# A change to a kernel

A Trainium2 kernel in raw Bass. Each change is traced through the code before it is run; then its result is given, and at the end why.

## The inputs

The reference program's inputs, by name, type and shape:

~~~text
L0_attn_x: float32 [4, 1024, 128]
L0_attn_Wq: float32 [128, 128]
L0_attn_bq: float32 [128]
L0_attn_Wk: float32 [128, 128]
L0_attn_bk: float32 [128]
L0_attn_Wv: float32 [128, 128]
L0_attn_bv: float32 [128]
L0_attn_Wo: float32 [128, 128]
L0_attn_bo: float32 [128]
L0_attn_rel_key: float32 [256, 8]
L0_ffn_w1_w: float32 [512, 128]
L0_ffn_w1_s: float32 [512]
L0_ffn_w2_w: float32 [512, 128]
L0_ffn_w2_s: float32 [512]
L0_ffn_h1_w: float32 [512, 512]
L0_ffn_h1_s: float32 [512]
L0_ffn_h2_w: float32 [512, 512]
L0_ffn_h2_s: float32 [512]
L0_ffn_w3_w: float32 [128, 512]
L0_ffn_w3_s: float32 [128]
~~~

## The kernel

This version passes the check below. Parts that the changes do not touch are left out, as marked.

~~~python
import concourse.bass as bass
from concourse import mybir
from contextlib import ExitStack
F32 = mybir.dt.float32
F32R = mybir.dt.float32r
BF16 = mybir.dt.bfloat16
ALU = mybir.AluOpType
ACT = mybir.ActivationFunctionType
AX = mybir.AxisListType
B, S, E = 4, 1024, 128
HD, H = 8, 16
P = 256
HID = 512
TOK = B * S
BLK = 128
NB = S // BLK
HG = 4
UNITS = B * H // HG
# ... lines 19 to 21 left out
EPS = 1e-5
SCALE = float(HD) ** -0.5
MASKED = -1.0e30
GROUPS = [(0,), (1, 7), (2, 6), (3, 5), (4,)]
NG = len(GROUPS)
STEPS = NG * HG
RCH = 16
CHUNKS = 2 * BLK // RCH
HALF = CHUNKS // 2
QB = HG * NB
BG = H // HG
UNIT_QK = PARTS * HD * HG * S
# ... lines 34 to 40 stand in the diff
def ap(handle, offset, dims):
    return bass.AP(handle, offset, dims)
def wait_alone(eng, sem, value, passed):
    eng.wait_ge(sem, value)
    eng.sem_inc(passed, 1)
def turns(eng, n, body):
    body(0, True)
    with eng.Fori(1, n) as i:
        body(i, False)
def attention_ffn(nc, x, Wq, bq, Wk, bk, Wv, bv, Wo, bo, rel, w1, s1, w2, s2, h1, sh1, h2, sh2, w3, s3, out):
    with ExitStack() as ctx:
        ctx.enter_context(nc.allow_non_contiguous_dma(reason="small parameters"))
        build(nc, ctx, x, Wq, bq, Wk, bk, Wv, bv, Wo, bo, rel, w1, s1, w2, s2, h1, sh1, h2, sh2, w3, s3, out)
def build(nc, ctx, x, Wq, bq, Wk, bk, Wv, bv, Wo, bo, rel, w1, s1, w2, s2, h1, sh1, h2, sh2, w3, s3, out):
    def sb(name, shape, dt=F32, where=ctx):
        return where.enter_context(nc.sbuf_tensor(name, shape, dt))
    def ps(name, shape, where=ctx):
        return where.enter_context(nc.psum_tensor(name, shape, F32))
    def sem(name):
        return ctx.enter_context(nc.semaphore(name))
# ... lines 61 to 63 left out
    v_dram = nc.dram_tensor("v_dram", [B, BG, 128, NB, HG, 32], F32, kind="Internal")
    g_dram = nc.dram_tensor("g_dram", [HD, PARTS, P], BF16, kind="Internal")
    gx_dram = nc.dram_tensor("gx_dram", [HD, 2], F32, kind="Internal")
    ident = sb("ident", [128, 128])
    rel_w = sb("rel_w", [KROWS, P + BLK], BF16)
    o_all = sb("o_all", [128, UNITS * NB * 32])
    one = ExitStack()
# ... lines 71 to 83 left out
    mv = sb("mv", [128, NB, 2], F32, one)
# ... lines 85 to 94 left out
    pone = ExitStack()
    p_tr, p_q, p_k, p_v = (ps(n, [128, S], pone) for n in ("p_tr", "p_q", "p_k", "p_v"))
# ... lines 97 to 116 left out
    LNS = 5
    PRT = 14
    with nc.Block() as block:
        @block.sync
        def _(sp):
            for dst, src in ((wq_sb[:, :], Wq), (wk_sb[:, :], Wk), (wv_sb[:, :], Wv),
# ... lines 123 to 127 left out
                sp.dma_start(dst, src).then_inc(s_par, 16)
            sp.dma_start(xin[:, :, :], ap(x.tensor, 0, [[E, 128], [128 * E, NB], [1, E]])).then_inc(s_xin, 16)
# ... lines 130 to 139 left out
            def batch(b, first):
                sp.wait_ge(s_xh, b + 1)
                nxt = (b + 1) % B
                sp.dma_start(xin[:, :, :], ap(x.tensor, nxt * (S * E), [[E, 128], [128 * E, NB], [1, E]])).then_inc(s_xin, 16)
                sp.wait_ge(s_vst, b + 1)
                for g in range(BG):
                    sp.dma_start(ap(v_dram, b * (128 * NB * H * 32) + g * (128 * NB * HG * 32),
                                    [[NB * HG * 32, 128], [HG * 32, NB], [1, HG * 32]]),
                                 v_st[:, :, g * HG:(g + 1) * HG, :].rearrange("p n h d -> p n (h d)")).then_inc(s_vout, 16)
                sp.wait_ge(s_part, b * PRT + 9)
                for g in range(BG):
                    rows = slice(g * HG * HD, (g + 1) * HG * HD)
                    for part in range(PARTS):
                        sp.dma_start(ap(q_dram, b * (BG * UNIT_QK) + g * UNIT_QK + part * (HD * HG * S),
                                        [[S, HG], [HG * S, HD], [1, S]]), q_parts[rows, part, :]).then_inc(s_qst, 16)
                        sp.dma_start(ap(k_dram, b * (BG * UNIT_QK) + g * UNIT_QK + part * (HG * S),
                                        [[S, HG], [PARTS * HG * S, HD], [1, S]]), k_parts[rows, part, :]).then_inc(s_kst, 16)
                sp.wait_ge(s_part, b * PRT + PRT)
                for g in range(BG):
                    sp.dma_start(ap(m_dram, b * (H * PARTS * S) + g * (HG * PARTS * S), [[S, HG], [HG * S, PARTS], [1, S]]),
                                 m_parts[g * HG:(g + 1) * HG, :, :]).then_inc(s_mst, 16)
            turns(sp, B, batch)
            sp.wait_ge(s_xin, 16 * (B + 1))
            sp.wait_ge(s_vout, 16 * (BG) * B)
            sp.wait_ge(s_qst, 16 * PARTS * BG * B)
            sp.wait_ge(s_kst, 16 * PARTS * BG * B)
            sp.wait_ge(s_mst, 16 * BG * B)
        @block.gpsimd
        def _(pool):
            def step(ins, n):
                ins.then_inc(s_pool, 1)
                pool.wait_ge(s_pool, n)
            step(nc.gpsimd.memset(rel_w[64:KROWS, :], 0.0), 1)
            step(nc.gpsimd.memset(ident[:, :], 0.0), 2)
            step(nc.gpsimd.memset(hmask[:, :], 1.0), 3)
            step(nc.gpsimd.memset(v_st[:, :, :, HD:32], 0.0), 4)
            step(nc.gpsimd.affine_select(out=ident[:, :], in_=ident[:, :], compare_op=ALU.not_equal, fill=1.0,
                                         base=0, pattern=[[-1, 128]], channel_multiplier=1), 5)
            step(nc.gpsimd.affine_select(out=hmask[:, :], in_=hmask[:, :], compare_op=ALU.is_ge, fill=0.0,
                                         base=0, pattern=[[-HD, H]], channel_multiplier=1), 6)
            step(nc.gpsimd.affine_select(out=hmask[:, :], in_=hmask[:, :], compare_op=ALU.is_ge, fill=0.0,
                                         base=HD - 1, pattern=[[HD, H]], channel_multiplier=-1), 7)
            step(nc.gpsimd.memset(v_st[:, :, :, HD:HD + 1], 1.0), 8)
        @block.vector
        def _(dve):
            dve.wait_ge(s_par, 8 * 16)
            nc.vector.tensor_tensor(kb_c[:, :], bk_c[:, :], r0_c[:, :], ALU.add).then_inc(s_gs, 1)
            nc.vector.tensor_scalar(rel_s[:, :], rel_t[:, :], rel_t[:, 0:1], None, ALU.subtract).then_inc(s_gs, 1)
# ... lines 188 to 192 left out
            nc.vector.tensor_tensor(rel_r[:, :], rel_s[:, :], rel_p[:, 0, :], ALU.subtract).then_inc(s_gs, 1)
# ... lines 194 to 196 left out
            nc.vector.tensor_tensor(rel_p[:, 2, :], rel_r[:, :], rel_p[:, 1, :], ALU.subtract).then_inc(s_gs, 1)
            dve.wait_ge(s_gld, 16)
            dve.wait_ge(s_pool, 8)
            def batch(b, first):
                def ln_wait(k):
                    dve.wait_ge(s_ln, b * LNS + k)
# ... lines 203 to 208 left out
                wait_alone(dve, s_ln, b * LNS + 1, s_alone)
# ... lines 210 to 213 left out
                nc.vector.tensor_scalar(var_e[:, :], mv[:, :, 1], EPS, None, ALU.add).then_inc(s_ln, 1)
                dve.wait_ge(s_std, b + 1)
                nc.vector.reciprocal(rstd[:, :], std[:, :]).then_inc(s_ln, 1)
                ln_wait(4)
                nc.vector.scalar_tensor_tensor(out=nmr[:, :], in0=mv[:, :, 0], scalar=-1.0, in1=rstd[:, :],
                                               op0=ALU.mult, op1=ALU.mult).then_inc(s_ln, 1)
# ... lines 220 to 263 left out
        def _(act):
            act.wait_ge(s_gs, 1)
            act.wait_ge(s_par, 8 * 16)
            def batch(b, first):
# ... lines 268 to 300 left out
        def _(pe):
            pe.wait_ge(s_par, 8 * 16)
            pe.wait_ge(s_pool, 8)
            def batch(b, first):
# ... lines 305 to 382 left out
        for j, col, _ in tile_cols(g):
# ... lines 384 to 392 left out
    with nc.Block() as block:
        @block.sync
        def _(sp):
            def load_qk(u, p):
                sp.dma_start(q_sb[p][0:ROWS, :], ap(q_dram, u * UNIT_QK,
                             [[HG * S, PARTS * HD], [0, PARTS], [1, HG * S]])).then_inc(t_q[p], 16)
                sp.dma_start(q_sb[p][ROWS:ROWS + PARTS, :], ap(m_dram, u * (HG * PARTS * S),
                             [[HG * S, PARTS], [1, HG * S]])).then_inc(t_q[p], 16)
                sp.dma_start(k_sb[p][0:ROWS, :], ap(k_dram, u * UNIT_QK,
                             [[0, PARTS], [HG * S, PARTS * HD], [1, HG * S]])).then_inc(t_k[p], 16)
            def load_v(u, p):
                sp.dma_start(v_sb[p][:, :, :], ap(v_dram, u * (128 * NB * HG * 32),
                             [[NB * HG * 32, 128], [HG * 32, NB], [1, HG * 32]])).then_inc(t_v[p], 16)
            sp.wait_ge(t_ones, 4)
            for p in range(2):
                load_qk(p, p)
                load_v(p, p)
            with sp.Fori(0, UNITS // 2 - 1) as i:
                for p in range(2):
                    sp.wait_ge(t_s, i * (2 * STEPS) + (p + 1) * STEPS)
                    load_qk(i * 2 + p + 2, p)
                    sp.wait_ge(t_pv, i * (2 * NG) + (p + 1) * NG)
                    load_v(i * 2 + p + 2, p)
        @block.gpsimd
        def _(pool):
# ... lines 418 to 422 left out
            def masks(n, buf, c):
                r = c * RCH
                wait_alone(pool, t_bev, n[0], t_alone)
                nc.gpsimd.affine_select(out=bias_q(buf, 2, c), in_=bias_q(buf, 0, c), compare_op=ALU.is_ge, fill=0.0,
                                        base=-1 - r, pattern=[[0, QB], [-1, RCH]], channel_multiplier=1).then_inc(t_far, 1)
                wait_alone(pool, t_far, n[1], t_alone)
                nc.gpsimd.affine_select(out=bias_q(buf, 0, c), in_=bias_q(buf, 0, c), compare_op=ALU.is_ge, fill=MASKED,
                                        base=r, pattern=[[0, QB], [1, RCH]], channel_multiplier=-1).then_inc(t_near, 1)
# ... lines 431 to 440 left out
        def _(pe):
# ... lines 442 to 454 left out
            def relative(before, p, c, first=False):
# ... lines 456 to 459 left out
                bank = p_b[c % 2]
# ... lines 461 to 484 left out
            def unit(u, p, last_unit):
                T0 = u * STEPS
                for s in range(HG, STEPS):
                    g, h = divmod(s, HG)
                    scores(T0 + s, p, s)
                    if g == 1 and h == 1:
                        pe.wait_ge(t_v[p], loads(u, p))
# ... lines 492 to 512 left out
            turn = [None]
            def loads(u, p):
# ... lines 515 to 526 left out
            with pe.Fori(1, UNITS // 2 - 1) as i:
                turn[0] = i
                for p in range(2):
                    unit(i * 2 + p, p, False)
            turn[0] = UNITS // 2 - 1
            unit(UNITS - 2, 0, False)
            unit(UNITS - 1, 1, True)
        @block.vector
        def _(dve):
            def add(T, p, s):
                g, h = divmod(s, HG)
                dve.wait_ge(t_s, T + 1)
                for j, col, n in tile_cols(g):
# ... lines 540 to 542 left out
                    cols = p_s[s % 2][:, col:col + nb * BLK].rearrange("p (k x) -> p k x", x=BLK)
                    last = nc.vector.tensor_tensor(cols, cols, term, ALU.add)
# ... lines 545 to 553 left out
            def unit(u, p, last_unit):
                for s in range(HG, STEPS):
                    add(u * STEPS + s, p, s)
# ... lines 557 to 559 left out
                if not last_unit:
                    ready(u + 1)
                    for s in range(HG):
                        add((u + 1) * STEPS + s, 1 - p, s)
                dve.wait_ge(t_otr, u + 1)
                o_t = p_o[:, :].rearrange("p (q d) -> p q d", d=32)
                nc.vector.reciprocal(o_rcp[:, :], o_t[:, :, HD]).then_inc(t_rcp, 1)
                dve.wait_ge(t_rcp, u + 1)
                dst = o_all[:, bass.ds(u * (QB * HD), QB * HD)]
                nc.vector.tensor_tensor(dst.rearrange("p (q d) -> p q d", d=HD), o_t[:, :, 0:HD],
                                        o_rcp[:, :].unsqueeze(2).broadcast_to([128, QB, HD]), ALU.mult).then_inc(t_o, 1)
# ... lines 571 to 574 left out
            for s in range(HG):
                add(s, 0, s)
            unit(0, 0, False)
            unit(1, 1, False)
            with dve.Fori(1, UNITS // 2 - 1) as i:
# ... lines 580 to 583 left out
        @block.scalar
        def _(act):
            def exps(u, p, s):
                g, h = divmod(s, HG)
                act.wait_ge(t_add, u * STEPS + s + 1)
                width = sum(n for _, _, n in tile_cols(g)) * BLK
                nc.scalar.activation(probs[(p + g) % 2][:, h, 0:width], p_s[s % 2][:, 0:width], ACT.Exp,
                                     scale=SCALE).then_inc(t_exp, 1)
            def copy_bank(n, buf, c):
                act.wait_ge(t_bmm, n)
                nc.scalar.activation(bias_q(buf, 1, c), p_b[c % 2][:, :].rearrange("p (r q) -> p q r", q=QB),
                                     ACT.Copy).then_inc(t_beva, 1)
            def unit(u, p, last_unit):
# ... lines 597 to 611 left out
                nc.scalar.activation(o_raw[:, :], p_o[:, :], ACT.Copy).then_inc(t_oraw, 1)
# ... lines 613 to 616 left out
                copy_bank(c + 1, 0, c)
            for s in range(HG):
                exps(0, 0, s)
            unit(0, 0, False)
            unit(1, 1, False)
            with act.Fori(1, UNITS // 2 - 1) as i:
                for p in range(2):
                    unit(i * 2 + p, p, False)
            unit(UNITS - 2, 0, False)
            unit(UNITS - 1, 1, True)
    ptwo.close()
    two.close()
# ... lines 629 to 932 stand in the diff
def kernel(**inputs):
    import numpy as _np
    import concourse.bacc as _bacc
    from concourse import mybir as _mybir
    from concourse.bass_utils import run_bass_kernel_spmd as _run
    nc = _bacc.Bacc("TRN2", target_bir_lowering=False, num_devices=1)
    arrays, args = {}, []
    for name in _INS:
        a = _np.ascontiguousarray(inputs[name])
        arrays[f"in_{name}_dram"] = a
        args.append(nc.dram_tensor(f"in_{name}_dram", a.shape, _mybir.dt.from_np(a.dtype), kind="ExternalInput").ap())
    args.append(nc.dram_tensor("out_dram", (B, S, E), _mybir.dt.float32, kind="ExternalOutput").ap())
# ... lines 945 to 947 left out
~~~

## The check

Each version is built for the chip and then run in the instruction-level simulator with its race detector on. The run must end, and the outputs must be finite and agree with the reference within bounds. A version can fail by a data race, a semaphore race, a deadlock, NaN or inf, wrong values, a read of memory that it has not written, or a refusal by the build. The simulator fills memory that was never written with NaN and refuses most reads of bytes that still belong to an earlier tile.

## Change 1, to the kernel above

~~~diff
--- before.py
+++ after.py
@@ -34,7 +34,9 @@
 KINDS = 3
 BIASCOLS = QB * KINDS * BLK
 FC = 512
-NFC = TOK // FC
+NC = S // FC
+NT = FC // 128
+NZ = 4
 HC = HID // 128
 def is_first(u):
     return isinstance(u, int) and u == 0
@@ -629,304 +631,411 @@
     stage3(nc, ctx, sb, ps, sem, ident, o_all, x, Wo, bo, w1, s1, w2, s2, h1, sh1, h2, sh2, w3, s3, out)
 def stage3(nc, ctx, sb, ps, sem, ident, o_all, x, Wo, bo, w1, s1, w2, s2, h1, sh1, h2, sh2, w3, s3, out):
     wo_sb = sb("wo_sb", [128, 128])
-    bo_b = sb("bo_b", [128, NB, 128])
+    bo_b = sb("bo_b", [128, NC * NT, 128])
     s1_c, s2_c, sh1_c, sh2_c = (sb(n, [128, HC]) for n in ("s1_c", "s2_c", "sh1_c", "sh2_c"))
     s3_c = sb("s3_c", [128, 1])
     WEIGHTS = [("w1", w1, HC, E), ("w2", w2, HC, E), ("h1", h1, HC, HID), ("h2", h2, HC, HID), ("w3", w3, 1, HID)]
-    wnat = [sb(f"{n}_nat", [128, rows, cols]) for n, _, rows, cols in WEIGHTS]
     whi = [sb(f"{n}_hi", [128, cols // 128, rows * 128], F32R) for n, _, rows, cols in WEIGHTS]
     wlo = [sb(f"{n}_lo", [128, cols // 128, rows * 128], F32R) for n, _, rows, cols in WEIGHTS]
     x1_all = sb("x1_all", [128, TOK])
-    x1T_hi = sb("x1T_hi", [128, TOK], F32R)
-    x1T_lo = sb("x1T_lo", [128, TOK], F32R)
-    big = ExitStack()
-    xres = sb("xres", [128, NB, 128], F32, big)
-    o_cur = sb("o_cur", [128, NB, 128], F32, big)
-    oT = sb("oT", [128, S], F32, big)
-    y = sb("y", [128, NB, 128], F32, big)
-    x1c = sb("x1c", [128, NB, 128], F32, big)
-    st3 = sb("st3", [128, NB, 6], F32, big)
-    mv3 = sb("mv3", [128, NB, 2], F32, big)
-    ve3, sd3, rs3, nm3 = (sb(n, [128, NB], F32, big) for n in ("ve3", "sd3", "rs3", "nm3"))
-    pb = ExitStack()
-    p_w = [ps(f"p_w{k}", [128, 512], pb) for k in range(4)]
-    p_a = ps("p_a", [128, S], pb)
-    p_y = ps("p_y", [128, S], pb)
+    x1T_hi = sb("x1T_hi", [128, S], F32R)
+    x1T_lo = sb("x1T_lo", [128, S], F32R)
+    act_f = [sb(f"act_f{k}", [128, HC, FC]) for k in range(NC)]
+    xres = sb("xres", [128, NB, 128])
+    o_cur = sb("o_cur", [128, NB, 128])
+    oT = sb("oT", [128, S])
+    y = sb("y", [128, NB, 128])
+    zT = sb("zT", [128, S])
+    res = sb("res", [128, NB, 128])
+    st3, st4 = (sb(n, [128, NB, 6]) for n in ("st3", "st4"))
+    mv3, mv4 = (sb(n, [128, NB, 2]) for n in ("mv3", "mv4"))
+    ve3, sd3, rs3, nm3, ve4, sd4, rs4 = (sb(n, [128, NB]) for n in ("ve3", "sd3", "rs3", "nm3", "ve4", "sd4", "rs4"))
+    nat = ExitStack()
+    wnat = [sb(f"{n}_nat", [128, rows, cols], F32, nat) for n, _, rows, cols in WEIGHTS]
+    nat.close()
+    hid_hi = [[sb(f"hid{k}_{l}_hi", [128, HC, FC], F32R) for l in range(2)] for k in range(NC)]
+    hid_lo = [[sb(f"hid{k}_{l}_lo", [128, HC, FC], F32R) for l in range(2)] for k in range(NC)]
+    p_z = [ps(f"p_z{k}", [128, FC]) for k in range(NZ)]
+    p_pre = [ps(f"p_pre{k}", [128, FC]) for k in range(NC)]
+    p_post = [ps(f"p_post{k}", [128, FC]) for k in range(NC)]
     a_alone = sem("a_alone")
-    a_ld = sem("a_ld")
+    a_small = sem("a_small")
+    a_wl = [sem(f"a_wl{n}") for n in range(len(WEIGHTS))]
     a_w = sem("a_w")
     a_whi, a_wlo = sem("a_whi"), sem("a_wlo")
-    a_x = sem("a_x")
-    a_oc = sem("a_oc")
-    a_tr = sem("a_tr")
-    a_oT = sem("a_oT")
-    a_y = sem("a_y")
-    a_ln = sem("a_ln")
-    a_sd = sem("a_sd")
-    a_keep = sem("a_keep")
-    a_xtr = sem("a_xtr")
-    a_hi, a_lo = sem("a_hi"), sem("a_lo")
-    LNS = 14
-    wbanks = []
-    for w, (_, _, rows, cols) in enumerate(WEIGHTS):
-        for k in range(cols // 128):
-            wbanks.append((w, k, rows))
+    r_x = sem("r_x")
+    r_oc = sem("r_oc")
+    r_otr, r_oT = sem("r_otr"), sem("r_oT")
+    r_y = sem("r_y")
+    r_dv = sem("r_dv")
+    r_sd = sem("r_sd")
+    r_xtr, r_hi, r_lo = sem("r_xtr"), sem("r_hi"), sem("r_lo")
+    f_z = sem("f_z")
+    f_act = sem("f_act")
+    f_mul = sem("f_mul")
+    f_hi, f_lo = sem("f_hi"), sem("f_lo")
+    w_zT, w_tr, w_dv, w_sd, w_out = sem("w_zT"), sem("w_tr"), sem("w_dv"), sem("w_sd"), sem("w_out")
+    PRE, POST = 15, 6
+    ACTS = 3 * HC * NC
+    ZT = NC * (2 * HC + 2 * HC + 1)
+    TILES = [(0, k, w, o) for k in range(NC) for o in range(HC) for w in range(2)]
+    TILES += [(l, k, l + 1, o) for l in (1, 2) for k in range(NC) for o in range(HC)]
+    TILES += [(3, k, 4, 0) for k in range(NC)]
+    assert len(TILES) == ZT
+    def split_of(l, k, o):
+        return (l * NC + k) * HC + o
+    def reader(idx):
+        l, k, w, o = TILES[idx]
+        if l == 3:
+            return w_zT, NC, k
+        if l == 0 and w == 1:
+            return f_mul, NC * HC, k * HC + o
+        return f_act, ACTS, split_of(l, k, o)
+    wbanks = [(w, k, rows) for w, (_, _, rows, cols) in enumerate(WEIGHTS) for k in range(cols // 128)]
     with nc.Block() as block:
         @block.sync
         def _(sp):
-            loads = [(wo_sb[:, :], Wo), (bo_b[:, :, :], ap(bo.tensor, 0, [[0, 128], [0, NB], [1, 128]])),
-                     (s3_c[:, :], s3.rearrange("(p a) -> p a", a=1))]
-            loads += [(d[:, :], ap(v.tensor, 0, [[1, 128], [128, HC]]))
-                      for d, v in ((s1_c, s1), (s2_c, s2), (sh1_c, sh1), (sh2_c, sh2))]
-            loads += [(d[:, :, :], v.rearrange("(r p) c -> p r c", p=128)) for d, (_, v, _, _) in zip(wnat, WEIGHTS)]
-            for dst, src in loads:
-                sp.dma_start(dst, src).then_inc(a_ld, 16)
-            def batch(b, first):
-                if not first:
-                    sp.wait_ge(a_ln, b * LNS)
-                sp.dma_start(xres[:, :, :], ap(x.tensor, b * (S * E), [[E, 128], [128 * E, NB], [1, E]])).then_inc(a_x, 16)
-            turns(sp, B, batch)
+            def weight(n):
+                sp.dma_start(wnat[n][:, :, :], WEIGHTS[n][1].rearrange("(r p) c -> p r c", p=128)).then_inc(a_wl[n], 16)
+            weight(0)
+            weight(1)
+            for dst, src in [(wo_sb[:, :], Wo), (bo_b[:, :, :], ap(bo.tensor, 0, [[0, 128], [0, NB], [1, 128]])),
+                             (s3_c[:, :], s3.rearrange("(p a) -> p a", a=1))] + \
+                    [(d[:, :], ap(v.tensor, 0, [[1, 128], [128, HC]]))
+                     for d, v in ((s1_c, s1), (s2_c, s2), (sh1_c, sh1), (sh2_c, sh2))]:
+                sp.dma_start(dst, src).then_inc(a_small, 16)
+            def tokens(n):
+                sp.dma_start(xres[:, :, :], ap(x.tensor, n * (S * E), [[E, 128], [128 * E, NB], [1, E]])).then_inc(r_x, 16)
+            def store(n):
+                sp.wait_ge(w_dv, n * POST + POST)
+                sp.dma_start(ap(out.tensor, n * (S * E), [[E, 128], [128 * E, NB], [1, E]]),
+                             res[:, :, :]).then_inc(w_out, 16)
+            tokens(0)
+            for n in range(2, len(WEIGHTS)):
+                weight(n)
+            sp.wait_ge(r_dv, 9)
+            tokens(1)
+            def turn(n):
+                sp.wait_ge(r_dv, n * PRE + 9)
+                tokens(n + 1)
+                store(n - 1)
+            with sp.Fori(1, B - 1) as n:
+                turn(n)
+            store(B - 2)
+            store(B - 1)
+            sp.wait_ge(w_out, 16 * B)
+        @block.gpsimd
+        def _(pool):
+            def gather(n, first):
+                if not first:
+                    pool.wait_ge(r_otr, n * NC)
+                src = o_all[:, bass.ds(n * (NB * 128), NB * 128)].rearrange("p (g n d) -> p n g d", g=BG, n=NB)
+                nc.gpsimd.tensor_copy(o_cur[:, :, :].rearrange("p n (g d) -> p n g d", g=BG), src).then_inc(r_oc, 1)
+            turns(pool, B, gather)
         @block.tensor
         def _(pe):
-            pe.wait_ge(a_ld, 12 * 16)
-            for n, (w, k, rows) in enumerate(wbanks):
-                if n >= 4:
-                    pe.wait_ge(a_whi, n - 3)
-                    pe.wait_ge(a_wlo, n - 3)
+            def weight_bank(i):
+                w, k, rows = wbanks[i]
+                if k == 0:
+                    pe.wait_ge(a_wl[w], 16)
+                if i >= NZ:
+                    pe.wait_ge(a_whi, i - NZ + 1)
+                    pe.wait_ge(a_wlo, i - NZ + 1)
                 for r in range(rows):
-                    last = nc.tensor.transpose(p_w[n % 4][:, r * 128:(r + 1) * 128],
+                    last = nc.tensor.transpose(p_z[i % NZ][:, r * 128:(r + 1) * 128],
                                                wnat[w][:, r, k * 128:(k + 1) * 128], ident[:, :])
                 last.then_inc(a_w, 1)
-            def batch(b, first):
-                pe.wait_ge(a_oc, b + 1)
-                if not first:
-                    pe.wait_ge(a_lo, b)
-                for t in range(NB):
-                    last = nc.tensor.transpose(p_a[:, t * 128:(t + 1) * 128], o_cur[:, t, :], ident[:, :])
-                last.then_inc(a_tr, 1)
-                pe.wait_ge(a_oT, b + 1)
-                for t in range(NB):
-                    last = nc.tensor.matmul(p_y[:, t * 128:(t + 1) * 128], oT[:, t * 128:(t + 1) * 128], wo_sb[:, :],
-                                            start=True, stop=True)
-                last.then_inc(a_y, 1)
-                pe.wait_ge(a_ln, b * LNS + 14)
-                for t in range(NB):
-                    last = nc.tensor.transpose(p_a[:, t * 128:(t + 1) * 128], y[:, t, :], ident[:, :])
-                last.then_inc(a_xtr, 1)
-            turns(pe, B, batch)
+            def transposes(dst, src, t0):
+                for t in range(NT):
+                    last = nc.tensor.transpose(dst[:, t * 128:(t + 1) * 128], src(t0 + t), ident[:, :])
+                return last
+            def pre_outputs(n, first):
+                pe.wait_ge(r_oc, n + 1)
+                if not first:
+                    pe.wait_ge(r_lo, n * NC)
+                for k in range(NC):
+                    transposes(p_pre[k], lambda t: o_cur[:, t, :], k * NT).then_inc(r_otr, 1)
+            def pre_project(n):
+                for k in range(NC):
+                    pe.wait_ge(r_oT, n * NC + k + 1)
+                    for t in range(NT):
+                        c = (k * NT + t) * 128
+                        last = nc.tensor.matmul(p_pre[k][:, t * 128:(t + 1) * 128], oT[:, c:c + 128], wo_sb[:, :],
+                                                start=True, stop=True)
+                    last.then_inc(r_y, 1)
+            def pre_hidden(n):
+                pe.wait_ge(r_dv, n * PRE + PRE)
+                for k in range(NC):
+                    transposes(p_pre[k], lambda t: y[:, t, :], k * NT).then_inc(r_xtr, 1)
+            def post_transpose(n, first):
+                for k in range(NC):
+                    pe.wait_ge(w_zT, n * NC + k + 1)
+                    if k == 0 and not first:
+                        pe.wait_ge(w_dv, n * POST)
+                    transposes(p_post[k], lambda t: zT[:, t * 128:(t + 1) * 128], k * NT).then_inc(w_tr, 1)
+            def layer(n, l, k, first):
+                if l == 0:
+                    if k == 0:
+                        pe.wait_ge(r_lo, n * NC + NC)
+                    hi, lo = [x1T_hi[:, k * FC:(k + 1) * FC]], [x1T_lo[:, k * FC:(k + 1) * FC]]
+                else:
+                    pe.wait_ge(f_lo, n * ACTS + split_of(l - 1, k, HC - 1) + 1)
+                    hi, lo = ([t[k][(l + 1) % 2][:, j, :] for j in range(HC)] for t in (hid_hi, hid_lo))
+                for idx, (tl, tk, w, o) in enumerate(TILES):
+                    if (tl, tk) != (l, k):
+                        continue
+                    if idx >= NZ:
+                        s, per, place = reader(idx - NZ)
+                        pe.wait_ge(s, n * per + place + 1)
+                    elif not first:
+                        s, per, place = reader(max(i for i in range(ZT) if i % NZ == idx))
+                        pe.wait_ge(s, n * per + place + 1 - per)
+                    bank = p_z[idx % NZ]
+                    cols = slice(o * 128, (o + 1) * 128)
+                    for j in range(len(hi)):
+                        nc.tensor.matmul(bank[:, :], whi[w][:, j, cols], hi[j], start=(j == 0), stop=False)
+                        nc.tensor.matmul(bank[:, :], whi[w][:, j, cols], lo[j], start=False, stop=False)
+                        last = nc.tensor.matmul(bank[:, :], wlo[w][:, j, cols], hi[j], start=False,
+                                                stop=(j == len(hi) - 1))
+                    last.then_inc(f_z, 1)
+            pe.wait_ge(a_small, 7 * 16)
+            weight_bank(0)
+            weight_bank(1)
+            pre_outputs(0, True)
+            pre_project(0)
+            for i in range(2, len(wbanks)):
+                weight_bank(i)
+            pe.wait_ge(a_wlo, len(wbanks))
+            pre_hidden(0)
+            def turn(n, first, last):
+                if not last:
+                    pre_outputs(n + 1, False)
+                layer(n, 0, 0, first)
+                if not first:
+                    post_transpose(n - 1, isinstance(n, int) and n == 1)
+                if not last:
+                    pre_project(n + 1)
+                layer(n, 0, 1, first)
+                for l in (1, 2):
+                    for k in range(NC):
+                        layer(n, l, k, first)
+                if not last:
+                    pre_hidden(n + 1)
+                for k in range(NC):
+                    layer(n, 3, k, first)
+            turn(0, True, False)
+            turn(1, False, False)
+            with pe.Fori(2, B - 1) as n:
+                turn(n, False, False)
+            turn(B - 1, False, True)
+            post_transpose(B - 1, False)
         @block.scalar
         def _(act):
-            for n, (w, k, rows) in enumerate(wbanks):
-                act.wait_ge(a_w, n + 1)
-                nc.scalar.activation(whi[w][:, k, :], p_w[n % 4][:, 0:rows * 128], ACT.Copy).then_inc(a_whi, 1)
-            def batch(b, first):
-                if not first:
-                    act.wait_ge(a_tr, b)
-                src = o_all[:, bass.ds(b * (NB * 128), NB * 128)].rearrange("p (g n d) -> p n g d", g=BG, n=NB)
-                nc.scalar.activation(o_cur[:, :, :].rearrange("p n (g d) -> p n g d", g=BG), src,
-                                     ACT.Copy).then_inc(a_oc, 1)
-                act.wait_ge(a_tr, b + 1)
-                if not first:
-                    act.wait_ge(a_y, b)
-                nc.scalar.activation(oT[:, :], p_a[:, :], ACT.Copy).then_inc(a_oT, 1)
-                act.wait_ge(a_ln, b * LNS + 4)
-                nc.scalar.activation(sd3[:, :], ve3[:, :], ACT.Sqrt).then_inc(a_sd, 1)
-                act.wait_ge(a_ln, b * LNS + 8)
-                nc.scalar.activation(x1_all[:, bass.ds(b * S, S)], x1c[:, :, :].rearrange("p n e -> p (n e)"),
-                                     ACT.Copy).then_inc(a_keep, 1)
-                act.wait_ge(a_ln, b * LNS + 11)
-                nc.scalar.activation(sd3[:, :], ve3[:, :], ACT.Sqrt).then_inc(a_sd, 1)
-                act.wait_ge(a_xtr, b + 1)
-                nc.scalar.activation(x1T_hi[:, bass.ds(b * S, S)], p_a[:, :], ACT.Copy).then_inc(a_hi, 1)
-            turns(act, B, batch)
+            def weight_bank(i):
+                w, k, rows = wbanks[i]
+                act.wait_ge(a_w, i + 1)
+                nc.scalar.activation(whi[w][:, k, :], p_z[i % NZ][:, 0:rows * 128], ACT.Copy).then_inc(a_whi, 1)
+            def pre_oT(n, first):
+                if not first:
+                    act.wait_ge(r_y, n * NC)
+                for k in range(NC):
+                    act.wait_ge(r_otr, n * NC + k + 1)
+                    nc.scalar.activation(oT[:, k * FC:(k + 1) * FC], p_pre[k][:, :], ACT.Copy).then_inc(r_oT, 1)
+            def pre_root(n, which):
+                act.wait_ge(r_dv, n * PRE + (5, 12)[which])
+                nc.scalar.activation(sd3[:, :], ve3[:, :], ACT.Sqrt).then_inc(r_sd, 1)
+            def pre_hi(n, first):
+                if not first:
+                    act.wait_ge(f_z, (n - 1) * ZT + 2 * HC * NC)
+                for k in range(NC):
+                    act.wait_ge(r_xtr, n * NC + k + 1)
+                    nc.scalar.activation(x1T_hi[:, k * FC:(k + 1) * FC], p_pre[k][:, :], ACT.Copy).then_inc(r_hi, 1)
+            def activations(n, l, k, first):
+                fn, sc = ((ACT.Silu, s1_c), (ACT.Gelu, sh1_c), (ACT.Gelu, sh2_c))[l]
+                if l == 0 and not first:
+                    act.wait_ge(f_lo, n * ACTS + split_of(2, k, HC - 1) + 1 - ACTS)
+                for idx, (tl, tk, w, o) in enumerate(TILES):
+                    if (tl, tk) == (l, k) and not (l == 0 and w == 1):
+                        act.wait_ge(f_z, n * ZT + idx + 1)
+                        nc.scalar.activation(act_f[k][:, o, :], p_z[idx % NZ][:, :], fn,
+                                             scale=sc[:, o:o + 1]).then_inc(f_act, 1)
+            def outputs(n, first):
+                if not first:
+                    act.wait_ge(w_tr, n * NC)
+                for k in range(NC):
+                    idx = ZT - NC + k
+                    act.wait_ge(f_z, n * ZT + idx + 1)
+                    nc.scalar.activation(zT[:, k * FC:(k + 1) * FC], p_z[idx % NZ][:, :], ACT.Copy,
+                                         scale=s3_c[:, 0:1]).then_inc(w_zT, 1)
+            def post_root(n):
+                act.wait_ge(w_dv, n * POST + 3)
+                nc.scalar.activation(sd4[:, :], ve4[:, :], ACT.Sqrt).then_inc(w_sd, 1)
+            act.wait_ge(a_small, 7 * 16)
+            weight_bank(0)
+            weight_bank(1)
+            pre_oT(0, True)
+            pre_root(0, 0)
+            for i in range(2, 6):
+                weight_bank(i)
+            pre_root(0, 1)
+            for i in range(6, len(wbanks)):
+                weight_bank(i)
+            pre_hi(0, True)
+            def turn(n, first, last):
+                activations(n, 0, 0, first)
+                if not last:
+                    pre_oT(n + 1, False)
+                activations(n, 0, 1, first)
+                if not last:
+                    pre_root(n + 1, 0)
+                if not first:
+                    post_root(n - 1)
+                activations(n, 1, 0, first)
+                activations(n, 1, 1, first)
+                if not last:
+                    pre_root(n + 1, 1)
+                activations(n, 2, 0, first)
+                activations(n, 2, 1, first)
+                if not last:
+                    pre_hi(n + 1, False)
+                outputs(n, first)
+            turn(0, True, False)
+            with act.Fori(1, B - 1) as n:
+                turn(n, False, False)
+            turn(B - 1, False, True)
+            post_root(B - 1)
         @block.vector
         def _(dve):
-            for n, (w, k, rows) in enumerate(wbanks):
-                dve.wait_ge(a_whi, n + 1)
-                nc.vector.tensor_tensor(wlo[w][:, k, :], p_w[n % 4][:, 0:rows * 128],
+            def weight_bank(i):
+                w, k, rows = wbanks[i]
+                dve.wait_ge(a_whi, i + 1)
+                nc.vector.tensor_tensor(wlo[w][:, k, :], p_z[i % NZ][:, 0:rows * 128],
                                         whi[w][:, k, :].bitcast(F32), ALU.subtract).then_inc(a_wlo, 1)
-            dve.wait_ge(a_ld, 12 * 16)
-            def batch(b, first):
-                def step(ins, k):
-                    ins.then_inc(a_ln, 1)
-                    dve.wait_ge(a_ln, b * LNS + k)
-                def norm(src, k, sd):
-                    for t in range(NB):
-                        last = nc.vector.bn_stats(st3[:, t, :], src[:, t, :])
-                    last.then_inc(a_ln, 1)
-                    wait_alone(dve, a_ln, b * LNS + k + 1, a_alone)
-                    for t in range(NB):
-                        last = nc.vector.bn_aggr(mv3[:, t, :], st3[:, t, :])
-                    step(last, k + 2)
-                    nc.vector.tensor_scalar(ve3[:, :], mv3[:, :, 1], EPS, None, ALU.add).then_inc(a_ln, 1)
-                    dve.wait_ge(a_sd, b * 2 + sd)
-                    step(nc.vector.reciprocal(rs3[:, :], sd3[:, :]), k + 4)
-                    step(nc.vector.scalar_tensor_tensor(out=nm3[:, :], in0=mv3[:, :, 0], scalar=-1.0, in1=rs3[:, :],
-                                                        op0=ALU.mult, op1=ALU.mult), k + 5)
-                dve.wait_ge(a_y, b + 1)
-                if not first:
-                    dve.wait_ge(a_xtr, b)
-                step(nc.vector.tensor_tensor(y[:, :, :], p_y[:, :].rearrange("p (n e) -> p n e", n=NB), bo_b[:, :, :],
-                                             ALU.add), 1)
-                norm(y, 1, 1)
+            def statistics(st, mv, ve, src, chain, base, k):
+                for t in range(NB):
+                    last = nc.vector.bn_stats(st[:, t, :], src(t))
+                last.then_inc(chain, 1)
+                wait_alone(dve, chain, base + k, a_alone)
+                for t in range(NB):
+                    last = nc.vector.bn_aggr(mv[:, t, :], st[:, t, :])
+                last.then_inc(chain, 1)
+                dve.wait_ge(chain, base + k + 1)
+                nc.vector.tensor_scalar(ve[:, :], mv[:, :, 1], EPS, None, ALU.add).then_inc(chain, 1)
+            def pre_step(ins, n, k):
+                ins.then_inc(r_dv, 1)
+                dve.wait_ge(r_dv, n * PRE + k)
+            def scale_shift(n, k):
+                pre_step(nc.vector.reciprocal(rs3[:, :], sd3[:, :]), n, k)
+                pre_step(nc.vector.scalar_tensor_tensor(out=nm3[:, :], in0=mv3[:, :, 0], scalar=-1.0, in1=rs3[:, :],
+                                                        op0=ALU.mult, op1=ALU.mult), n, k + 1)
+            def x1_rows(n):
+                return x1_all[:, bass.ds(n * S, S)].rearrange("p (t e) -> p t e", e=E)
+            def pre_y(n, first):
+                if not first:
+                    dve.wait_ge(r_xtr, n * NC)
+                for k in range(NC):
+                    dve.wait_ge(r_y, n * NC + k + 1)
+                    nc.vector.tensor_tensor(y[:, k * NT:(k + 1) * NT, :], p_pre[k][:, :].rearrange("p (t e) -> p t e", e=E),
+                                            bo_b[:, k * NT:(k + 1) * NT, :], ALU.add).then_inc(r_dv, 1)
+                dve.wait_ge(r_dv, n * PRE + 2)
+                statistics(st3, mv3, ve3, lambda t: y[:, t, :], r_dv, n * PRE, 3)
+            def pre_x1(n):
+                dve.wait_ge(r_sd, n * 2 + 1)
+                scale_shift(n, 6)
                 for t in range(NB):
                     last = nc.vector.tensor_scalar(y[:, t, :], y[:, t, :], rs3[:, t:t + 1], nm3[:, t:t + 1],
                                                    ALU.mult, ALU.add)
-                step(last, 7)
-                dve.wait_ge(a_x, b * 16 + 16)
-                if not first:
-                    dve.wait_ge(a_keep, b)
-                step(nc.vector.tensor_tensor(x1c[:, :, :], y[:, :, :], xres[:, :, :], ALU.add), 8)
-                norm(x1c, 8, 2)
+                pre_step(last, n, 8)
+                dve.wait_ge(r_x, n * 16 + 16)
+                pre_step(nc.vector.tensor_tensor(x1_rows(n), y[:, :, :], xres[:, :, :], ALU.add), n, 9)
+                statistics(st3, mv3, ve3, lambda t: x1_all[:, bass.ds(n * S + t * E, E)], r_dv, n * PRE, 10)
+            def pre_xh(n):
+                dve.wait_ge(r_sd, n * 2 + 2)
+                scale_shift(n, 13)
                 for t in range(NB):
-                    last = nc.vector.tensor_scalar(y[:, t, :], x1c[:, t, :], rs3[:, t:t + 1], nm3[:, t:t + 1],
-                                                   ALU.mult, ALU.add)
-                last.then_inc(a_ln, 1)
-                dve.wait_ge(a_hi, b + 1)
-                nc.vector.tensor_tensor(x1T_lo[:, bass.ds(b * S, S)], p_a[:, :],
-                                        x1T_hi[:, bass.ds(b * S, S)].bitcast(F32), ALU.subtract).then_inc(a_lo, 1)
-            turns(dve, B, batch)
-    pb.close()
-    big.close()
-    act_f = sb("act_f", [128, HC, FC])
-    prod = sb("prod", [128, HC, FC])
-    hid_hi = [sb(f"hid{k}_hi", [128, HC, FC], F32R) for k in range(2)]
-    hid_lo = [sb(f"hid{k}_lo", [128, HC, FC], F32R) for k in range(2)]
-    zT = sb("zT", [128, FC])
-    NT = FC // 128
-    st4 = sb("st4", [128, NT, 6])
-    mv4 = sb("mv4", [128, NT, 2])
-    ve4, sd4, rs4, nm4 = (sb(n, [128, NT]) for n in ("ve4", "sd4", "rs4", "nm4"))
-    yn = sb("yn", [128, NT, 128])
-    res = sb("res", [128, NT, 128])
-    p_z = [ps(f"p_z{k}", [128, FC]) for k in range(6)]
-    p_t = ps("p_t", [128, FC])
-    f_alone = sem("f_alone")
-    f_z = sem("f_z")
-    f_act = sem("f_act")
-    f_mul = sem("f_mul")
-    f_hi = sem("f_hi")
-    f_lo = sem("f_lo")
-    f_zT = sem("f_zT")
-    f_tr = sem("f_tr")
-    f_ln = sem("f_ln")
-    f_sd = sem("f_sd")
-    f_out = sem("f_out")
-    ZT = 4 * HC + 1
-    FLN = 6
-    with nc.Block() as block:
-        @block.sync
-        def _(sp):
-            def chunk(c, first):
-                sp.wait_ge(f_ln, c * FLN + FLN)
-                sp.dma_start(ap(out.tensor, c * (FC * E), [[E, 128], [128 * E, NT], [1, E]]),
-                             res[:, :, :]).then_inc(f_out, 16)
-            turns(sp, NFC, chunk)
-            sp.wait_ge(f_out, 16 * NFC)
-        @block.tensor
-        def _(pe):
-            def chunk(c, first):
-                def layer(tile, w, o, hi, lo):
-                    bank = p_z[tile % 6]
-                    cols = slice(o * 128, (o + 1) * 128)
-                    n = len(hi)
-                    for k in range(n):
-                        nc.tensor.matmul(bank[:, :], whi[w][:, k, cols], hi[k], start=(k == 0), stop=False)
-                        nc.tensor.matmul(bank[:, :], whi[w][:, k, cols], lo[k], start=False, stop=False)
-                        last = nc.tensor.matmul(bank[:, :], wlo[w][:, k, cols], hi[k], start=False, stop=(k == n - 1))
-                    last.then_inc(f_z, 1)
-                xin_hi, xin_lo = [x1T_hi[:, bass.ds(c * FC, FC)]], [x1T_lo[:, bass.ds(c * FC, FC)]]
+                    last = nc.vector.tensor_scalar(y[:, t, :], x1_all[:, bass.ds(n * S + t * E, E)], rs3[:, t:t + 1],
+                                                   nm3[:, t:t + 1], ALU.mult, ALU.add)
+                last.then_inc(r_dv, 1)
+            def pre_lo(n):
+                for k in range(NC):
+                    c = slice(k * FC, (k + 1) * FC)
+                    dve.wait_ge(r_hi, n * NC + k + 1)
+                    nc.vector.tensor_tensor(x1T_lo[:, c], p_pre[k][:, :], x1T_hi[:, c].bitcast(F32),
+                                            ALU.subtract).then_inc(r_lo, 1)
+            def post_statistics(n):
+                for k in range(NC):
+                    dve.wait_ge(w_tr, n * NC + k + 1)
+                statistics(st4, mv4, ve4, lambda t: p_post[t // NT][:, (t % NT) * 128:(t % NT + 1) * 128],
+                           w_dv, n * POST, 1)
+            def post_out(n, first):
+                dve.wait_ge(w_sd, n + 1)
+                nc.vector.reciprocal(rs4[:, :], sd4[:, :]).then_inc(w_dv, 1)
+                dve.wait_ge(w_dv, n * POST + 4)
+                if not first:
+                    dve.wait_ge(w_out, n * 16)
+                for t in range(NB):
+                    last = nc.vector.tensor_scalar(res[:, t, :], p_post[t // NT][:, (t % NT) * 128:(t % NT + 1) * 128],
+                                                   mv4[:, t, 0:1], rs4[:, t:t + 1], ALU.subtract, ALU.mult)
+                last.then_inc(w_dv, 1)
+                dve.wait_ge(w_dv, n * POST + 5)
+                nc.vector.tensor_tensor(res[:, :, :], res[:, :, :], x1_rows(n), ALU.add).then_inc(w_dv, 1)
+            def split(n, l, k, o):
+                src, place = act_f[k][:, o, :], split_of(l, k, o)
+                nc.vector.tensor_copy(hid_hi[k][l % 2][:, o, :], src).then_inc(f_hi, 1)
+                dve.wait_ge(f_hi, n * ACTS + place + 1)
+                nc.vector.tensor_tensor(hid_lo[k][l % 2][:, o, :], src, hid_hi[k][l % 2][:, o, :].bitcast(F32),
+                                        ALU.subtract).then_inc(f_lo, 1)
+            def gated(n, k):
                 for o in range(HC):
-                    for w in range(2):
-                        tile = 2 * o + w
-                        if tile == 4:
-                            if not first:
-                                pe.wait_ge(f_zT, c)
-                        if tile == 6:
-                            pe.wait_ge(f_act, c * (3 * HC) + 1)
-                        if tile == 7:
-                            pe.wait_ge(f_mul, c * HC + 1)
-                        layer(tile, w, o, xin_hi, xin_lo)
-                for l in range(2):
-                    pe.wait_ge(f_lo, c * (3 * HC) + (l + 1) * HC)
-                    hi, lo = ([t[l % 2][:, k, :] for k in range(HC)] for t in (hid_hi, hid_lo))
-                    for o in range(HC):
-                        layer((2 + l) * HC + o, 2 + l, o, hi, lo)
-                pe.wait_ge(f_lo, c * (3 * HC) + 3 * HC)
-                layer(4 * HC, 4, 0, *([t[0][:, k, :] for k in range(HC)] for t in (hid_hi, hid_lo)))
-                pe.wait_ge(f_zT, c + 1)
-                if not first:
-                    pe.wait_ge(f_ln, c * FLN)
-                for t in range(NT):
-                    last = nc.tensor.transpose(p_t[:, t * 128:(t + 1) * 128], zT[:, t * 128:(t + 1) * 128], ident[:, :])
-                last.then_inc(f_tr, 1)
-            turns(pe, NFC, chunk)
-        @block.scalar
-        def _(act):
-            def chunk(c, first):
+                    idx = TILES.index((0, k, 1, o))
+                    dve.wait_ge(f_z, n * ZT + idx + 1)
+                    dve.wait_ge(f_act, n * ACTS + split_of(0, k, o) + 1)
+                    nc.vector.scalar_tensor_tensor(out=act_f[k][:, o, :], in0=p_z[idx % NZ][:, :],
+                                                   scalar=s2_c[:, o:o + 1], in1=act_f[k][:, o, :],
+                                                   op0=ALU.mult, op1=ALU.mult).then_inc(f_mul, 1)
+                    dve.wait_ge(f_mul, n * (NC * HC) + k * HC + o + 1)
+                    split(n, 0, k, o)
+            def splits(n, l, k):
                 for o in range(HC):
-                    act.wait_ge(f_z, c * ZT + 2 * o + 1)
-                    if not first:
-                        act.wait_ge(f_lo, c * (3 * HC))
-                    nc.scalar.activation(act_f[:, o, :], p_z[(2 * o) % 6][:, :], ACT.Silu,
-                                         scale=s1_c[:, o:o + 1]).then_inc(f_act, 1)
-                for l, sc in ((0, sh1_c), (1, sh2_c)):
-                    for o in range(HC):
-                        tile = (2 + l) * HC + o
-                        act.wait_ge(f_z, c * ZT + tile + 1)
-                        nc.scalar.activation(act_f[:, o, :], p_z[tile % 6][:, :], ACT.Gelu,
-                                             scale=sc[:, o:o + 1]).then_inc(f_act, 1)
-                act.wait_ge(f_z, c * ZT + ZT)
-                nc.scalar.activation(zT[:, :], p_z[(4 * HC) % 6][:, :], ACT.Copy, scale=s3_c[:, 0:1]).then_inc(f_zT, 1)
-                act.wait_ge(f_ln, c * FLN + 3)
-                nc.scalar.activation(sd4[:, :], ve4[:, :], ACT.Sqrt).then_inc(f_sd, 1)
-            turns(act, NFC, chunk)
-        @block.vector
-        def _(dve):
-            def chunk(c, first):
-                def split(src, l, o, k):
-                    nc.vector.tensor_copy(hid_hi[l][:, o, :], src).then_inc(f_hi, 1)
-                    dve.wait_ge(f_hi, c * (3 * HC) + k + 1)
-                    nc.vector.tensor_tensor(hid_lo[l][:, o, :], src, hid_hi[l][:, o, :].bitcast(F32),
-                                            ALU.subtract).then_inc(f_lo, 1)
-                def step(ins, k):
-                    ins.then_inc(f_ln, 1)
-                    dve.wait_ge(f_ln, c * FLN + k)
-                if not first:
-                    dve.wait_ge(f_z, c * ZT)
-                for o in range(HC):
-                    dve.wait_ge(f_z, c * ZT + 2 * o + 2)
-                    dve.wait_ge(f_act, c * (3 * HC) + o + 1)
-                    nc.vector.scalar_tensor_tensor(out=prod[:, o, :], in0=p_z[(2 * o + 1) % 6][:, :],
-                                                   scalar=s2_c[:, o:o + 1], in1=act_f[:, o, :],
-                                                   op0=ALU.mult, op1=ALU.mult).then_inc(f_mul, 1)
-                    dve.wait_ge(f_mul, c * HC + o + 1)
-                    split(prod[:, o, :], 0, o, o)
-                for l in range(2):
-                    for o in range(HC):
-                        dve.wait_ge(f_act, c * (3 * HC) + (l + 1) * HC + o + 1)
-                        split(act_f[:, o, :], 1 - l, o, (l + 1) * HC + o)
-                dve.wait_ge(f_tr, c + 1)
-                for t in range(NT):
-                    last = nc.vector.bn_stats(st4[:, t, :], p_t[:, t * 128:(t + 1) * 128])
-                last.then_inc(f_ln, 1)
-                wait_alone(dve, f_ln, c * FLN + 1, f_alone)
-                for t in range(NT):
-                    last = nc.vector.bn_aggr(mv4[:, t, :], st4[:, t, :])
-                step(last, 2)
-                nc.vector.tensor_scalar(ve4[:, :], mv4[:, :, 1], EPS, None, ALU.add).then_inc(f_ln, 1)
-                dve.wait_ge(f_sd, c + 1)
-                step(nc.vector.reciprocal(rs4[:, :], sd4[:, :]), 4)
-                for t in range(NT):
-                    last = nc.vector.tensor_scalar(yn[:, t, :], p_t[:, t * 128:(t + 1) * 128], mv4[:, t, 0:1],
-                                                   rs4[:, t:t + 1], ALU.subtract, ALU.mult)
-                step(last, 5)
-                if not first:
-                    dve.wait_ge(f_out, c * 16)
-                nc.vector.tensor_tensor(res[:, :, :], yn[:, :, :],
-                                        x1_all[:, bass.ds(c * FC, FC)].rearrange("p (n e) -> p n e", n=NT),
-                                        ALU.add).then_inc(f_ln, 1)
-            turns(dve, NFC, chunk)
+                    dve.wait_ge(f_act, n * ACTS + split_of(l, k, o) + 1)
+                    split(n, l, k, o)
+            dve.wait_ge(a_small, 7 * 16)
+            weight_bank(0)
+            weight_bank(1)
+            pre_y(0, True)
+            pre_x1(0)
+            for i in range(2, 6):
+                weight_bank(i)
+            pre_xh(0)
+            for i in range(6, len(wbanks)):
+                weight_bank(i)
+            pre_lo(0)
+            def turn(n, first, last):
+                gated(n, 0)
+                if not last:
+                    pre_y(n + 1, False)
+                gated(n, 1)
+                if not first:
+                    post_statistics(n - 1)
+                splits(n, 1, 0)
+                if not last:
+                    pre_x1(n + 1)
+                if not first:
+                    post_out(n - 1, isinstance(n, int) and n == 1)
+                splits(n, 1, 1)
+                splits(n, 2, 0)
+                if not last:
+                    pre_xh(n + 1)
+                splits(n, 2, 1)
+                if not last:
+                    pre_lo(n + 1)
+            turn(0, True, False)
+            turn(1, False, False)
+            with dve.Fori(2, B - 1) as n:
+                turn(n, False, False)
+            turn(B - 1, False, True)
+            post_statistics(B - 1)
+            post_out(B - 1, False)
 _INS = ['L0_attn_x', 'L0_attn_Wq', 'L0_attn_bq', 'L0_attn_Wk', 'L0_attn_bk', 'L0_attn_Wv', 'L0_attn_bv', 'L0_attn_Wo',
         'L0_attn_bo', 'L0_attn_rel_key', 'L0_ffn_w1_w', 'L0_ffn_w1_s', 'L0_ffn_w2_w', 'L0_ffn_w2_s', 'L0_ffn_h1_w',
         'L0_ffn_h1_s', 'L0_ffn_h2_w', 'L0_ffn_h2_s', 'L0_ffn_w3_w', 'L0_ffn_w3_s']
~~~

### Trace

1. Diff, in order.
 - Constants: `NFC` goes; `NC=2`, `NT=4`, `NZ=4` come.
 - Buffers: `x1T_hi/lo` shrink to one batch. `act_f`, `zT`, `res` and statistics tiles move up. `wnat` sits in `nat`, closed before `hid_hi/hid_lo` are allocated.
 - PSUM: `p_z` 4, `p_pre` 2, `p_post` 2.
 - Semaphores: new `a_*`, `r_*`, `f_*`, `w_*` sets; `TILES` and `reader` give bank reuse.
 - Sync: per-weight semaphores, `tokens`, `store`. Pool: gathers `o_cur`. PE, ACT, DVE: one block in which batch n's FFN interleaves with preparation of n+1 and finishing of n-1.

2. Space. PSUM is 8 tiles of 2 KiB, exactly the 8 banks; the earlier stage's `ptwo.close()` precedes. SBUF in KiB: `o_all` 16, `whi`+`wlo` 44, `x1_all` 16, `x1T` 8, `act_f` 16, six 4 KiB tiles 24, `bo_b` 4, `hid` 64, small ones about 3. That is about 195 against roughly 208 usable on the Trainium skill's SBUF page, so more than 5 KiB is spare. `wnat` is 22 and lies under the 64 of `hid`.

3. Can a `hid` write land on `wnat` bytes still being read? The first `hid` write is `split` in DVE's `gated(0,0)`. DVE has by then passed `dve.wait_ge(a_whi, i + 1)` for i=13. ACT's increment 14 follows `act.wait_ge(a_w, 14)`, which fires after the last transpose reading `wnat`. The loads landed earlier through `a_wl[w]`. Every `hid` slice is written before `f_lo` lets PE read it. The handles are used in instructions emitted after `nat.close()`; the addresses are already fixed by the allocation, and no printed line rejects it.

4. Tile counts. l=0 gives idx 0-15, l=1 16-23, l=2 24-31, l=3 32-33, so `ZT`=34. PE calls layers in that order, so `f_z` numbering holds. Inside a batch, idx 4 waits reader(0): `f_act` at 24n+1; idx 7 waits reader(3): `f_mul` at 8n+2, place 1. Across batches, idx 0..3 wait for readers of 32, 33, 30, 31. With n=1: `w_zT`≥1, ≥2, `f_act`≥23, ≥24. These are the last users of banks 0,1,2,3. For n=0, `pe.wait_ge(a_wlo, 14)` frees the banks after the weight copies. Each `p_z` bank is handed over before its rewrite.

5. `hid` reuse. `split` with l=2 overwrites slot 0 read by layer 1. It waits `f_act` of (2,k,o), which waits `f_z` of layer 2, after layer 1; the Trainium skill's TensorE page says MATMULs complete in program order. Next batch's l=0 split waits `f_z` past 34n, after layer 3. l=1 slots likewise follow layer 2 of the old batch.

6. `act_f[k]`. Gelu of layer 1 overwrites gated data only after `f_z` of (1,k), and PE entered that layer after `f_lo` of (0,k,3). Silu of the next batch waits `f_lo` at 24n+split_of(2,k,3)+1-24: for n=1,k=0 that is 20, all of (2,0). Closed.

7. `r_dv` against `PRE`=15: y adds 1,2; statistics 3,4,5; reciprocal and shift 6,7; scaling 8; x1 9; statistics 10,11,12; scaling 13,14; xh 15. ACT roots wait 5 and 12; `tokens(n+1)` waits 9; `pre_hidden` waits 15. `w_dv`: 1,2,3, then 4,5,6, matching `POST`. Reads of `ve3`, `sd3`, `rs3` precede rewrites by `r_sd` or these values. `y` of n+1 is rewritten after `r_xtr` reaches (n+1)*2.

8. `p_pre`. Transposes of n+1 wait `r_lo` 2(n+1), after ACT's and DVE's reads. The projection into bank k waits `r_oT`, after ACT read bank k. `pre_hidden` waits `r_dv` 15, after the y adds. ACT's hi copy and DVE's lo subtraction of one bank are chained by `r_hi`. Could ACT and DVE meet in one bank? Only on different k.

9. `x1T`. `pre_hi(n+1)` waits `f_z` 34n+16, when both layer-0 halves of batch n are complete; `x1T_lo` follows via `r_hi`. PE's next layer 0 waits `r_lo` 2(n+1)+2 for its index. Closed.

10. `o_cur`, `oT`, `zT`, `p_post`. Pool waits `r_otr` 2n before overwriting `o_cur`; GpSimd touches only SBUF here. ACT waits `r_y` before `oT`, `w_tr` before `zT`. `post_transpose(0, True)` runs in turn 1 without a wait; later ones wait `w_dv` 6n for the prior `post_out`. DVE reads `p_post` after both `w_tr` counts.

11. Prologue deadlock? PE: banks 0,1, preparation, banks 2-13. ACT root 0 needs `r_dv` 5, which DVE reaches in `pre_y`. DVE's banks 2-5 come after `pre_x1`, reached with root 0; ACT's banks 2-5 come before root 1, which needs 12, already reached. PE bank 6 needs `a_wlo` 3, available. `pre_hidden(0)` then finds 15. No cycle.

12. Main loop deadlock? Turn 0: PE's `pre_project(1)` needs ACT's `pre_oT(1)`, after ACT's Silu half, which needs only layer (0,0). DVE's `pre_y(1)` follows `gated(0,0)`. Turn 1: `post_root(0)` needs DVE statistics after `gated(1,1)`, whose Silu ACT issued already. Root 1 of n+1 needs DVE's `pre_x1`, which precedes `splits(1,1)` and needs no later ACT work. `pre_hidden` needs `pre_xh`, after `splits(2,0)`. The last turn only drops the preparation.

13. Sync: tokens 0; tokens 1 after `r_dv` 9; n=1: tokens 2, store 0; n=2: tokens 3, store 1; then stores 2, 3 and `w_out` 64. In turn 2 DVE needs tokens 3, issued before store 1, so no cycle. `res` waits `w_out` 16n. `a_small` is seven DMAs, waited at 112.

14. Operands: `bn_stats` on `x1_all` now has a register offset, as other DVE operands here have; the gated op takes one PSUM input. F32R operands keep their writers `whi`, `wlo`, `hid`, `x1T`.

15. Forecast: no fault found. The riskiest new access is `hid` over `wnat`, closed by `dve.wait_ge(a_whi, i + 1)` behind `act.wait_ge(a_w, i + 1)`. What remains is builder treatment of handles used after `nat.close()`.

Verdict before the run: it passes the check (chance of passing: 79 in 100).

### Result

The version passed the check.

## Why change 1 passed

A near version deadlocked:

~~~text
DeadlockException: Deadlock detected!
simulate(): machine quiescent with 15 timeline(s) still parked — deadlock:
  Core 0: SP waits for DVE, DVE waits for SP.
  The program has branches, so an instruction said to be still to come may never run.
  Core 0: SP is stuck at I-7898 (FusedRegOps, just before kernel.py:711): w_dv (Sem174) is 3 and must be >= 6. DVE I-7294 (Recipr
~~~

From that version to this one:

~~~diff
--- before.py
+++ after.py
@@ -717,7 +717,7 @@
             tokens(1)
             def turn(n):
-                store(n - 1)
                 sp.wait_ge(r_dv, n * PRE + 9)
                 tokens(n + 1)
+                store(n - 1)
             with sp.Fori(1, B - 1) as n:
                 turn(n)
~~~

One easy place to break was the sync queue's order inside `turn`. In DVE's turn n, `pre_x1(n + 1)` stands before `post_out(n - 1, ...)`. It holds `dve.wait_ge(r_x, n * 16 + 16)` with its own n+1. So DVE needs `tokens(n + 1)` before it can finish the output that `store(n - 1)` waits for.

At n=1, DVE waits for `r_x` >= 48. `tokens(0)` and `tokens(1)` supply 32, and `tokens(2)` the last 16. The passing `turn` issues `tokens(n + 1)` ahead of `store(n - 1)`, so 48 arrives, `post_out(0)` takes `w_dv` from 3 to 6, and `store(0)` goes out. The line before `tokens(n + 1)`, `sp.wait_ge(r_dv, n * PRE + 9)`, asks at n=1 for 24, which `pre_x1(1)` gave in turn 0.

The near version put `store(n - 1)` first. SP then sat in `sp.wait_ge(w_dv, n * POST + POST)`, needing 6, with `tokens(2)` behind it. The message fits: `w_dv` "is 3 and must be >= 6", 3 being what `post_statistics(0)` leaves. DVE's wait is cut off in the message; it is likely the `r_x` wait, with the named reciprocal the `rs4` one still to come. The rule, that a queue stopped at a wait issues nothing behind it, comes from the code and the message.

On a chip. No chip run of this version is shown, and a pass in the simulator leaves that open.

The trace in hindsight. The forecast was right. Step 13 decided it: it ran the sync queue as "n=1: tokens 2, store 0; n=2: tokens 3, store 1" and saw that DVE needs the tokens before the store, the very order the near version reversed. It spelled the dependence out for turn 2; the near version's deadlock shows it already at n=1. No step's conclusion proves false here, but step 10's "without a wait" holds for `w_dv` only: `post_transpose(0, True)` still waits for `w_zT`. Step 15 called `hid` over `wnat` the riskiest access; the near run shows the token and store order also to be a live risk. The pass settles, for the build and the simulator, the one open doubt of step 15, the handles used after `nat.close()`. Step 2's space count does rest on left-out lines, since no printed line closes `one` or `pone`; the pass bears the count out.

To carry over. When a load and a store share one queue in a software-pipelined loop, check whether the store's wait needs compute that itself stands behind the load; if so, the load must be issued first.
